# A change to a kernel

A Trainium2 kernel in raw Bass. Each change is traced through the code before it is run; then its result is given, and at the end why.

## The inputs

From the reference program:

~~~python
kernel_name = 'mk_cond_seq_d4_seqx_r4_3f8c28'
~~~

The reference program's inputs, by name, type and shape:

~~~text
x: float32 [64, 64, 256]
cond_1024: float32 [64, 256]
mask_BxS_bk1: bool [64, 64]
L0_cond_norm1_w: float32 [256]
L0_cond_film1_w: float32 [256, 512]
L0_cond_film1_b: float32 [512]
L0_cond_q_w: float32 [256, 256]
L0_cond_q_b: float32 [256]
L0_cond_k_w: float32 [256, 256]
L0_cond_k_b: float32 [256]
L0_cond_v_w: float32 [256, 256]
L0_cond_v_b: float32 [256]
L0_cond_proj_w: float32 [256, 256]
L0_cond_proj_b: float32 [256]
L0_cond_norm2_w: float32 [256]
L0_cond_film2_w: float32 [256, 512]
L0_cond_film2_b: float32 [512]
L0_cond_mlp_w1: float32 [256, 1024]
L0_cond_mlp_b1: float32 [1024]
L0_cond_mlp_w2: float32 [1024, 256]
L0_cond_mlp_b2: float32 [256]
L1_cond_g1: float32 [256]
L1_cond_g2: float32 [256]
L1_cond_w_qkv: float32 [256, 768]
L1_cond_b_qkv: float32 [768]
L1_cond_w_ao: float32 [256, 256]
L1_cond_b_ao: float32 [256]
L1_cond_w_fc: float32 [256, 2048]
L1_cond_b_fc: float32 [2048]
L1_cond_w_fo: float32 [1024, 256]
L1_cond_b_fo: float32 [256]
L1_cond_w_t1: float32 [256, 512]
L1_cond_b_t1: float32 [512]
L1_cond_w_t2: float32 [256, 1024]
L1_cond_b_t2: float32 [1024]
L2_cond_W_mod: float32 [256, 1536]
L2_cond_b_mod: float32 [1536]
L2_cond_W_qkv: float32 [256, 3072]
L2_cond_W_out: float32 [1024, 256]
L2_cond_b_out: float32 [256]
L2_cond_W1: float32 [256, 1024]
L2_cond_b1: float32 [1024]
L2_cond_W2: float32 [1024, 256]
L2_cond_b2: float32 [256]
L3_cond_qkv_w: float32 [768, 256]
L3_cond_qkv_b: float32 [768]
L3_cond_proj_w: float32 [256, 256]
L3_cond_proj_b: float32 [256]
L3_cond_fc1_w: float32 [1024, 256]
L3_cond_fc1_b: float32 [1024]
L3_cond_fc2_w: float32 [256, 1024]
L3_cond_fc2_b: float32 [256]
L3_cond_ada_w: float32 [1536, 256]
L3_cond_ada_b: float32 [1536]
~~~

## The kernel

This version passes the check below. Parts that the changes do not touch are left out, as marked.

~~~python
from contextlib import ExitStack
import numpy as np
import concourse.bass as bass
from concourse import mybir
ALU = mybir.AluOpType
ACT = mybir.ActivationFunctionType
AX = mybir.AxisListType
F32 = mybir.dt.float32
F32R = mybir.dt.float32r
U8 = mybir.dt.uint8
P = 128
S = 64
D = 256
DC = D // P
BLK = 512
SEQ = BLK // S
TILES = BLK // P
PAIRS = 8
HID = 8
HW = 17
MASKED = 4e9
CREDIT = 2
PHASES = [(kind, layer) for layer in range(4) for kind in ("attn", "mlp")]
UP = {("attn", 0): DC * 768, ("mlp", 0): DC * 1024, ("attn", 1): DC * 1280, ("mlp", 1): DC * 2048,
      ("attn", 2): DC * 3072, ("mlp", 2): DC * 1024, ("attn", 3): DC * 768, ("mlp", 3): DC * 1024}
DOWN = {(kind, layer): (8 if kind == "mlp" or layer == 2 else 2) * D for kind, layer in PHASES}
EPS = (1e-6, float(np.finfo(np.float32).eps), 1e-5, 1e-6)
SCORE_SCALE = (1 / 16, 1 / 4, 1 / 8, 1 / 4)
MOD = {("attn", 0): (0, 2, None), ("mlp", 0): (4, 6, None), ("attn", 1): (10, 8, None), ("mlp", 1): (14, 12, None),
       ("attn", 2): (18, 16, 20), ("mlp", 2): (24, 22, 26), ("attn", 3): (30, 28, 32), ("mlp", 3): (36, 34, 38)}
MODS = 40
MOD_COLS = {"film": DC * 1024, "t1": DC * 512, "mod2": DC * 1536, "mod3": DC * 1536, "t2": DC * 1024}
VEC = {}
# ... lines 34 to 36 left out
                  ("o2", 2), ("u2", 8), ("d2", 2),
                  ("q3", 2), ("k3", 2), ("v3", 2), ("o3", 2), ("u3", 8), ("d3", 2),
                  ("even", 1), ("odd", 1), ("cos", S), ("sin", S), ("ident", P)):
    VEC[_name] = (sum(n for _, n in VEC.values()), _n)
VECS = sum(n for _, n in VEC.values())
def order_of(kind, layer):
    own = lambda s, k=0: (s, k, False)
    nxt = lambda s, k=0: (s, k, True)
    norm = [nxt("stats"), nxt("norm"), nxt("turn")]
    if kind == "mlp":
        ahead = norm + [nxt("up", 0), nxt("up", 1)]
        body = []
        for k in range(2, HID):
            body += [own("up", k), own("down", k - 2)]
            if k == 3:
                body += [nxt("stats"), nxt("norm")]
        body += [nxt("turn"), own("down", 6), nxt("up", 0), own("down", 7), nxt("up", 1), own("back")]
        return ahead, body
    if layer == 0:
        ahead = norm + [nxt("q", 0), nxt("q", 1), nxt("k", 0), nxt("k", 1), nxt("v", 0), nxt("v", 1)]
        body = [own("scores"), nxt("stats"), nxt("norm"), own("even_out"), nxt("turn"), own("probs_t"), nxt("q", 0),
                own("pv"), nxt("q", 1), nxt("k", 0), own("proj"), nxt("k", 1), nxt("v", 0), nxt("v", 1), own("back")]
        return ahead, body
    if layer in (1, 3):
        ahead = norm + [nxt("q", 0), nxt("k", 0), nxt("q", 1), nxt("k", 1), nxt("v", 0), nxt("v", 1)]
        body = []
        for p in range(PAIRS):
            body += [own("scores", p)]
            body += [own("probs_t", p - 1)] if p >= 1 else []
            body += [own("pv", p - 2)] if p >= 2 else []
            body += {1: [nxt("stats")], 2: [nxt("norm")], 3: [nxt("turn")], 5: [nxt("q", 0)], 6: [nxt("k", 0)],
                     7: [nxt("q", 1)]}.get(p, [])
        body += [own("probs_t", 7), own("pv", 6), nxt("k", 1), own("pv", 7), nxt("v", 0), own("merge"), nxt("v", 1),
                 own("proj"), own("back")]
        return ahead, body
    ahead = norm + [nxt("v", j) for j in range(8)] + [nxt("q", 0), nxt("k", 0)]
    body = []
    for p in range(PAIRS):
        body += [own("scores", p)]
        body += [own("even_out", p - 1)] if p >= 1 else []
        body += [own("pv", p - 2), own("pv2", p - 2)] if p >= 2 else []
        body += [own("q", p + 1), own("k", p + 1)] if p < 7 else []
        body += [own("probs_t", p - 1)] if p >= 1 else []
        body += [own("proj", p - 3)] if p >= 3 else []
        body += {2: [nxt("stats")], 4: [nxt("norm")], 6: [nxt("turn")]}.get(p, [])
    body += [own("even_out", 7), own("pv", 6), own("proj", 5), own("pv2", 6), own("probs_t", 7), own("proj", 6),
             own("pv", 7), nxt("v", 0), own("pv2", 7)]
    body += [nxt("v", j) for j in range(1, 8)] + [own("proj", 7), nxt("q", 0), nxt("k", 0), own("back")]
    return ahead, body
def counts_of(kind, layer):
    c = dict(stats_raw=1, stats=1, mean_sq=1 if layer < 2 else 0, rstd_in=1, rstd=1, normed=1, eps_added=1, modded=2,
             h_hi=2, h=2, out_rows=2, x_done=1)
    if kind == "mlp":
        n = HID * (2 if layer == 1 else 1)
        c.update({"a_full0": 1, "a_full1": 1, "a_free0": 1, "a_free1": 1,
                  "s_full0": n // 2, "s_full1": n // 2, "s_free0": n // 2, "s_free1": n // 2,
                  "hid32": HID, "hid_hi": HID, "hid": HID, "down": HID, "gate_in": HID if layer == 1 else 0,
                  "back": 1})
        return c
    fills = {0: 8, 1: 12, 2: 26, 3: 8}[layer] // 2
    c.update({"a_full0": fills, "a_full1": fills, "a_free0": fills, "a_free1": fills})
    n = 1 if layer == 0 else PAIRS
    c.update({"s_full0": n - n // 2, "s_full1": n // 2, "s_free0": n - n // 2, "s_free1": n // 2,
              "row_max": n, "shifted": n * (2 if layer == 0 else 1), "probs": n, "t_full": n, "probs_t": n})
    if layer in (0, 2):
        c.update(row_sum=n, row_inv=n, even=n)
    if layer == 0:
        c.update(q=2, k=2, v=2, w_full=3, w_free=1, att_hi=2, att=2)
    if layer in (1, 3):
        c.update(o_full=n, o_inv=n // 2, o_free=n // 2, q=2 * 2, k=4 * 2, v=2 * 2, q32=2, w_full=3, w_free=1, att_hi=2, att=2)
    if layer == 1:
        c.update(rot_a=4, rot_b=4, k32=2)
    if layer == 3:
        c.update(masked=n, mask_k=1, mask_raw=1, mask=1)
    if layer == 2:
        c.update(q=n, k=n, v=8, pv1=n, o_full=n, o_free=n, att_hi=n, att=n, proj=n, w_full=1)
    return c
NAMES = sorted({name for ph in PHASES for name in counts_of(*ph)})
def build(nc, x_in, cond_in, mask_k_in, mask_q_in, vec_in, modw_in, weights_in, out, phases=len(PHASES)):
    batch = cond_in.shape[2]
    blocks = batch // SEQ
    tiles = blocks * TILES
    before = {name: [0] for name in NAMES}
    for ph in range(len(PHASES)):
        for name in NAMES:
            before[name].append(before[name][-1] + blocks * counts_of(*PHASES[ph]).get(name, 0))
    def n_at(name, ph, b, k):
        return b * counts_of(*PHASES[ph]).get(name, 0) + (CREDIT + before[name][ph] + k)
    with ExitStack() as ctx:
        sem = {name: ctx.enter_context(nc.semaphore(name)) for name in NAMES}
        x_loaded = ctx.enter_context(nc.semaphore("x_loaded"))
        vec_loaded = ctx.enter_context(nc.semaphore("vec_loaded"))
        modw_loaded = [ctx.enter_context(nc.semaphore(f"modw_loaded{i}")) for i in range(5)]
        mask_loaded = ctx.enter_context(nc.semaphore("mask_loaded"))
        w_staged = ctx.enter_context(nc.semaphore("w_staged"))
        w_hi_done = ctx.enter_context(nc.semaphore("w_hi_done"))
        w_ready = ctx.enter_context(nc.semaphore("w_ready"))
        consts_ready = ctx.enter_context(nc.semaphore("consts_ready"))
        keys_zeroed = ctx.enter_context(nc.semaphore("keys_zeroed"))
        zeroed = ctx.enter_context(nc.semaphore("zeroed"))
        mod_mm = ctx.enter_context(nc.semaphore("mod_mm"))
        mod_act = ctx.enter_context(nc.semaphore("mod_act"))
        mod_dve = ctx.enter_context(nc.semaphore("mod_dve"))
        waits_passed = ctx.enter_context(nc.semaphore("waits_passed"))
        stored = ctx.enter_context(nc.semaphore("stored"))
        at = [nc.sbuf_base + (-nc.sbuf_base) % 32]
        def place(name, shape, dt, where=None):
            size = int(np.prod(shape[1:])) * (1 if dt == U8 else 4)
            size += -size % 32
            offset = at[0] if where is None else where
            if where is None:
                at[0] += size
            assert offset + size <= nc.sbuf_usable_end, (name, offset, size)
            return nc.alloc_sbuf_tensor_at(name, shape, dt, offset=offset)
# ... lines 151 to 162 left out
        rstd = place("rstd", [P, TILES], F32)
        eps_t = place("eps_t", [P, 4, TILES], F32)
        half_t = place("half_t", [P, TILES], F32)
        mx = place("mx", [P, 2, SEQ], F32)
        sm = place("sm", [P, 2, SEQ], F32)
        ri = place("ri", [P, 2, SEQ], F32)
        mask_q = place("mask_q", [P, batch], F32)
        mask_q8 = place("mask_q8", [P, batch], U8)
        work = at[0]
        pb = place("pb", [P, 2, BLK], F32)
        pt = place("pt", [P, 2, BLK], F32)
        at_hi = place("at_hi", [P, 2, BLK], F32R)
        at_lo = place("at_lo", [P, 2, BLK], F32R)
# ... lines 176 to 185 left out
        for ph, (kind, layer) in enumerate(PHASES):
# ... lines 187 to 196 left out
        rot = place("rot", [P, 2, 2, BLK], F32, rot_at)
        assert free + 8192 + 16384 + 8704 + 4096 <= wb
        free3 = wa + 8 * 2048
        mask_k8 = place("mask_k8", [P, blocks * BLK], U8, free3)
        q0_sb = place("q0_sb", [P, DC, BLK], F32, free)
        v0_sb = place("v0_sb", [P, TILES, D], F32, free + 12288)
        mask_kf = place("mask_kf", [P, BLK], F32, free3 + 4096)
        mask_b = place("mask_b", [P, BLK], F32, free3 + 6144)
        v2_sb = place("v2_sb", [P, TILES, 1024], F32, wb + 32768)
        modw = place("modw", [P, sum(MOD_COLS.values())], F32, wb)
        cond = place("cond", [P, DC, batch], F32, work)
        cond_silu = place("cond_silu", [P, DC, batch], F32, work + 512)
        t1_g = place("t1_g", [P, DC, batch], F32, work + 1024)
        t1_h = place("t1_h", [P, DC, batch], F32, work + 1536)
        psum = ctx.enter_context(nc.psum_tensor("psum", [P, 8, 512], F32))
        A_BANK, S_BANK, T_BANK, O_BANK, W_BANK = 0, 2, 4, 5, 6
        acc_a = [psum[:, A_BANK + i, :] for i in range(2)]
        scores = [psum[:, S_BANK + i, :] for i in range(2)]
# ... lines 215 to 217 left out
        mlp_back = psum[:, T_BANK:T_BANK + 2, :]
        def col(name, k=0, n=1):
            o = VEC[name][0] + k
            return vec[:, o:o + n]
        ident = col("ident", 0, P)
        def by_seq(ap):
            return ap.rearrange("p (b k) -> p b k", k=S)
        def over_tokens(per_seq):
            return per_seq.unsqueeze(2).to_broadcast([per_seq.shape[0], per_seq.shape[1], S])
        def modulation(slot, c, b):
            return over_tokens(mod[:, slot + c, bass.ds(b * SEQ, SEQ)])
        def run_blocks(eng, ph, stage_of):
            ahead, body = order_of(*PHASES[ph])
            for s, k, _ in ahead:
                stage_of(ph, s, k, 0)
            with eng.Fori(0, blocks - 1) as i:
                for s, k, is_next in body:
                    stage_of(ph, s, k, i + 1 if is_next else i)
            for s, k, is_next in body:
                if not is_next:
                    stage_of(ph, s, k, blocks - 1)
        def a_slot(ph, s, k):
            layer = PHASES[ph][1]
            if s == "turn":
                return k
            if layer == 0:
                return {"q": 2, "k": 4, "v": 6}[s] + k
            if layer == 3:
                return {"q": 2 + 2 * k, "k": 3 + 2 * k, "v": 6 + k}[s]
            if layer == 1:
                return {"q": 2 + 4 * k, "k": 4 + 4 * k, "v": 10 + k}[s]
            return {"v": 2 + k, "q": 10 + 2 * k, "k": 11 + 2 * k}[s]
        def wait_alone(eng, semaphore, value):
            eng.wait_ge(semaphore, value)
            eng.sem_inc(waits_passed, 1)
        def last_h_reader(ph, b):
            if PHASES[ph][0] == "mlp":
                return sem["s_full1"], n_at("s_full1", ph, b, 0)
            return sem["a_full1"], n_at("a_full1", ph, b, 0)
        block = ctx.enter_context(nc.Block())
        @block.sync
        def _(sp):
# ... lines 260 to 267 left out
            sp.dma_start(xres[:, :, :], x_in.rearrange("t p d -> p t d")).then_inc(x_loaded, 16)
            sp.dma_start(mask_q8[:, :], mask_q_in).then_inc(mask_loaded, 16)
            for ph in range(phases):
                cols = (UP[PHASES[ph]] + DOWN[PHASES[ph]]) // blocks
# ... lines 272 to 289 left out
        def _(pe):
# ... lines 291 to 296 left out
            def mod_product(name, rhs, banks):
                n_out = MOD_COLS[name] // DC // P
                for m in range(n_out):
                    dst = psum[:, banks + m // 8, (m % 8) * batch:(m % 8) * batch + batch]
                    for kc in range(DC):
                        w = woff[name] + kc * (MOD_COLS[name] // DC) + m * P
                        ins = nc.tensor.matmul(dst, modw[:, w:w + P], rhs[:, kc, :], start=kc == 0, stop=kc == DC - 1)
                ins.then_inc(mod_mm, 1)
# ... lines 305 to 316 left out
            def weight(ph, part, kc, o, n=P):
                key = PHASES[ph]
                if part == "up":
                    c = kc * (UP[key] // DC) + o
                else:
                    c = UP[key] + kc * D + o
                return w_hi[ph][:, c:c + n], w_lo[ph][:, c:c + n]
            def project(dst, pairs, start=True, stop=True):
                for j, ((s_hi, s_lo), (m_hi, m_lo)) in enumerate(pairs):
                    nc.tensor.matmul(dst, s_lo, m_hi, start=start and j == 0, stop=False)
                    nc.tensor.matmul(dst, s_hi, m_lo, start=False, stop=False)
                    ins = nc.tensor.matmul(dst, s_hi, m_hi, start=False, stop=stop and j == len(pairs) - 1)
                return ins
            def fill_a(ph, b, n):
                pe.wait_ge(sem[f"a_free{n % 2}"], n_at(f"a_free{n % 2}", ph, b, n // 2))
                return acc_a[n % 2]
            def up_rows(ph, b, n, o):
                ins = project(fill_a(ph, b, n), [(weight(ph, "up", kc, o), (h_hi[:, kc, :], h_lo[:, kc, :]))
                                                 for kc in range(DC)])
                ins.then_inc(sem[f"a_full{n % 2}"], 1)
            def stage_of(ph, s, k, b):
# ... lines 338 to 401 left out
                    pe.wait_ge(sem["probs_t"], n_at("probs_t", ph, b, k))
# ... lines 403 to 406 left out
                    pe.wait_ge(sem["probs_t"], n_at("probs_t", ph, b, 1))
# ... lines 408 to 415 left out
                    pe.wait_ge(sem["probs_t"], n_at("probs_t", ph, b, k + 1))
# ... lines 417 to 430 left out
                        pe.wait_ge(sem["probs_t"], n_at("probs_t", ph, b, k + 1))
# ... lines 432 to 457 left out
                    ins.then_inc(sem["proj"], 1)
# ... lines 459 to 476 left out
                elif s == "down":
# ... lines 478 to 480 left out
                    for m in range(DC):
                        ins = project(wide[:, m, :], [(weight(ph, "down", k, m * P), (hid_hi[:, slot, :], hid_lo[:, slot, :]))],
                                      start=k == 0, stop=k == HID - 1)
                    ins.then_inc(sem["down"], 1)
                elif s == "back":
                    pe.wait_ge(sem["out_rows"], n_at("out_rows", ph, b, 2))
# ... lines 487 to 489 left out
                    for t in range(TILES):
                        for m in range(DC):
                            o = (t % 2) * D + m * P
                            ins = nc.tensor.transpose(dst[:, t // 2, o:o + P], y[:, m, t * P:(t + 1) * P], ident)
                    ins.then_inc(sem["back" if kind == "mlp" else "w_full"], 1)
            for ph in range(phases):
                pe.wait_ge(sem["x_done"], n_at("x_done", ph, 0, 1))
                pe.wait_ge(w_ready, sum((UP[PHASES[q]] + DOWN[PHASES[q]]) // part_of(q, blocks) for q in range(ph + 1)))
                run_blocks(pe, ph, stage_of)
        @block.scalar
        def _(act):
# ... lines 501 to 503 left out
            for kc in range(DC):
                nc.scalar.activation(t1_g[:, kc, :], psum[:, 1, (2 + kc) * batch:(3 + kc) * batch], ACT.Silu,
                                     bias=col("t1_b", 2 + kc)).then_inc(mod_act, 1)
            def stage_of(ph, s, k, b):
                kind, layer = PHASES[ph]
                c, j, slot = k // 4, k % 4, k % 2
                if s == "turn":
                    for m in range(DC):
                        act.wait_ge(sem["modded"], n_at("modded", ph, b, m + 1))
                        act.wait_ge(*last_h_reader(ph, b))
                        nc.scalar.activation(h_hi[:, m, :], hm[:, m, :], ACT.Copy).then_inc(sem["h_hi"], 1)
                elif s in ("q", "k", "v") and kind == "attn":
                    n = a_slot(ph, s, k)
                    full, fre = sem[f"a_full{n % 2}"], sem[f"a_free{n % 2}"]
                    src = acc_a[n % 2]
                    if layer == 0:
# ... lines 520 to 524 left out
                        else:
                            act.wait_ge(sem["s_full0"], n_at("s_full0", ph, b, 0))
                            dst = q0_sb if s == "q" else kk
                            nc.scalar.activation(dst[:, k, :], src, ACT.Identity, bias=col(f"{s}0", k)).then_inc(fre, 1)
                        act.wait_ge(fre, n_at(f"a_free{n % 2}", ph, b, n // 2 + 1))
                        act.sem_inc(sem[s], 1)
# ... lines 531 to 571 left out
                        act.wait_ge(sem["q32"], n_at("q32", ph, b, k + 1))
# ... lines 573 to 595 left out
                    nc.scalar.activation(pt[:, slot, :], probs_tp, ACT.Copy).then_inc(sem["probs_t"], 1)
# ... lines 597 to 608 left out
                    act.wait_ge(sem["proj"], n_at("proj", ph, b, k - 1))
# ... lines 610 to 630 left out
                    act.wait_ge(sem["down"], n_at("down", ph, b, k - 1))
                    nc.scalar.activation(hid_hi[:, slot, :], hid32[:, slot, :], ACT.Copy).then_inc(sem["hid_hi"], 1)
                elif s == "down" and k == HID - 1 and layer in (0, 1):
                    act.wait_ge(sem["down"], n_at("down", ph, b, HID))
                    act.wait_ge(sem["back"], n_at("back", ph, b, 0))
# ... lines 636 to 644 left out
        def _(dve):
            dve.wait_ge(vec_loaded, 32)
            def mod_bias(slots, first, n):
                nc.vector.tensor_tensor(mod[:, first:first + n, :],
                                        slots.rearrange("p (n b) -> p n b", b=batch)[:, 0:n, :],
                                        col("mod_b", first, n).unsqueeze(2).to_broadcast([P, n, batch]),
                                        ALU.add).then_inc(mod_dve, 1)
            def mod_scale(slot, norm):
                for c in range(DC):
                    ap = mod[:, slot + c, :]
                    if norm is None:
                        nc.vector.tensor_scalar(ap, ap, 1.0, None, ALU.add).then_inc(consts_ready, 1)
                    else:
                        nc.vector.tensor_scalar(ap, ap, 1.0, col("norm", norm + c), ALU.add, ALU.mult).then_inc(consts_ready, 1)
            dve.wait_ge(mod_act, 3)
            for kc in range(DC):
                nc.vector.scalar_tensor_tensor(t1_h[:, kc, :], psum[:, 1, kc * batch:(kc + 1) * batch], col("t1_b", kc),
                                               t1_g[:, kc, :], ALU.add, ALU.mult).then_inc(consts_ready, 1)
            dve.wait_ge(consts_ready, 2)
            dve.sem_inc(mod_dve, 1)
# ... lines 665 to 671 left out
            mod_bias(psum[:, 6, 0:full], 36, 4)
            for layer in range(4):
                nc.vector.memset(eps_t[:, layer, :], EPS[layer]).then_inc(mod_dve, 1)
            nc.vector.memset(half_t[:, :], -0.5).then_inc(mod_dve, 1)
            dve.wait_ge(mask_loaded, 16)
            dve.wait_ge(x_loaded, 16)
            nc.vector.tensor_copy(mask_q[:, :], mask_q8[:, :]).then_inc(mod_dve, 1)
            nc.vector.memset(pb[:, :, :], 0.0).then_inc(mod_dve, 1)
            dve.wait_ge(mod_dve, 1 + 6 + 5 + 1 + 1)
            for ph, norm in ((0, 0), (1, 2), (2, 4), (3, 6), (4, None), (5, None), (6, None), (7, None)):
                mod_scale(MOD[PHASES[ph]][0], norm)
            dve.wait_ge(consts_ready, 2 + 16)
            dve.sem_inc(sem["x_done"], 1)
            def stage_of(ph, s, k, b):
                kind, layer = PHASES[ph]
                c, j, slot = k // 4, k % 4, k % 2
                scale, shift, gate = MOD[PHASES[ph]]
                if s == "stats":
# ... lines 690 to 693 left out
                    for t in range(TILES):
                        ins = nc.vector.bn_aggr(mv[:, t, :], st[:, t, :])
                    ins.then_inc(sem["stats"], 1)
                    dve.wait_ge(sem["stats"], n_at("stats", ph, b, 1))
                    if layer < 2:
                        nc.vector.tensor_tensor(ms[:, :], mv[:, :, 0], mv[:, :, 0], ALU.mult).then_inc(sem["mean_sq"], 1)
                        dve.wait_ge(sem["mean_sq"], n_at("mean_sq", ph, b, 1))
                        nc.vector.tensor_tensor(ms[:, :], ms[:, :], mv[:, :, 1], ALU.add).then_inc(sem["rstd_in"], 1)
                    else:
                        nc.vector.tensor_copy(ms[:, :], mv[:, :, 1]).then_inc(sem["rstd_in"], 1)
# ... lines 704 to 712 left out
                elif s == "turn":
                    for m in range(DC):
                        n = n_at(f"a_full{m}", ph, b, 1)
                        dve.wait_ge(sem[f"a_full{m}"], n)
                        nc.vector.tensor_tensor(by_seq(hm[:, m, :]), by_seq(acc_a[m]), modulation(scale, m, b),
                                                ALU.mult).then_inc(sem[f"a_free{m}"], 1)
                    for m in range(DC):
                        dve.wait_ge(sem[f"a_free{m}"], n_at(f"a_free{m}", ph, b, 1))
                        nc.vector.tensor_tensor(by_seq(hm[:, m, :]), by_seq(hm[:, m, :]), modulation(shift, m, b),
                                                ALU.add).then_inc(sem["modded"], 1)
                    for m in range(DC):
                        dve.wait_ge(sem["h_hi"], n_at("h_hi", ph, b, m + 1))
                        nc.vector.tensor_tensor(h_lo[:, m, :], hm[:, m, :], h_hi[:, m, :].bitcast(F32),
                                                ALU.subtract).then_inc(sem["h"], 1)
                elif s in ("q", "k") and layer == 1:
                    n = a_slot(ph, s, k)
                    which = 0 if s == "q" else 1
# ... lines 730 to 734 left out
                    for u, (bias, tab, cnt) in enumerate(((f"{s}1", "cos", "rot_a"), (f"{s}s1", "sin", "rot_b"))):
                        dve.wait_ge(sem[f"a_full{u}"], n_at(f"a_full{u}", ph, b, n // 2 + 1))
                        nc.vector.scalar_tensor_tensor(by_seq(rot[:, which, u, :]), by_seq(acc_a[u]), col(bias, k),
                                                       col(tab, 0, S).unsqueeze(1).to_broadcast([P, SEQ, S]),
                                                       ALU.add, ALU.mult).then_inc(sem[cnt], 1)
                        dve.wait_ge(sem[cnt], n_at(cnt, ph, b, nth))
                        dve.sem_inc(sem[f"a_free{u}"], 1)
                elif s == "q" and layer == 3:
                    n = a_slot(ph, s, k)
                    dve.wait_ge(sem[f"a_full{n % 2}"], n_at(f"a_full{n % 2}", ph, b, n // 2 + 1))
                    dve.wait_ge(sem["q"], n_at("q", ph, b, 2 * k))
                    dve.wait_ge(sem["mask_k"], n_at("mask_k", ph, b, 1))
                    nc.vector.scalar_tensor_tensor(rot[:, 0, 0, :], acc_a[n % 2], col("q3", k), mask_kf[:, :],
                                                   ALU.add, ALU.mult).then_inc(sem["q32"], 1)
                    dve.wait_ge(sem["q32"], n_at("q32", ph, b, k + 1))
                    dve.sem_inc(sem[f"a_free{n % 2}"], 1)
                elif s == "scores" and layer == 0:
                    dve.wait_ge(sem["s_full0"], n_at("s_full0", ph, b, 1))
                    sc = scores[0][:, 0:TILES * S].rearrange("p (t k) -> p t k", k=S)
# ... lines 754 to 756 left out
                    for g in range(2):
                        rows = slice(g * S, (g + 1) * S)
                        ap = pb[rows, 0, :].rearrange("p (t g k) -> p t g k", g=2, k=S)[:, :, g, :]
                        nc.vector.tensor_tensor(ap, sc[rows], over_tokens(mx[rows, 0, 0:TILES]),
                                                ALU.subtract).then_inc(sem["shifted"], 1)
                    dve.wait_ge(sem["shifted"], n_at("shifted", ph, b, 2))
                    dve.sem_inc(sem["s_free0"], 1)
                elif s == "scores":
                    sc = by_seq(scores[slot])
                    dst = by_seq(pb[:, slot, :])
                    dve.wait_ge(sem[f"s_full{slot}"], n_at(f"s_full{slot}", ph, b, k // 2 + 1))
                    dve.wait_ge(sem["t_full"], n_at("t_full", ph, b, k - 1))
                    if layer == 3:
                        if k == 0:
                            dve.wait_ge(sem["mask"], n_at("mask", ph, b, 1))
                        nc.vector.tensor_tensor(pb[:, slot, :].rearrange("p (r w) -> p r w", w=P),
                                                scores[slot].rearrange("p (r w) -> p r w", w=P),
                                                mask_b[:, j * P:(j + 1) * P].unsqueeze(1).to_broadcast([P, 4, P]),
                                                ALU.add).then_inc(sem["masked"], 1)
                        dve.wait_ge(sem["masked"], n_at("masked", ph, b, k + 1))
                        dve.sem_inc(sem[f"s_free{slot}"], 1)
                        sc = dst
                    nc.vector.tensor_reduce(mx[:, slot, :], sc, AX.X, ALU.max).then_inc(sem["row_max"], 1)
                    dve.wait_ge(sem["row_max"], n_at("row_max", ph, b, k + 1))
                    nc.vector.tensor_tensor(dst, sc, over_tokens(mx[:, slot, :]), ALU.subtract).then_inc(sem["shifted"], 1)
                    if layer != 3:
                        dve.wait_ge(sem["shifted"], n_at("shifted", ph, b, k + 1))
                        dve.sem_inc(sem[f"s_free{slot}"], 1)
                elif s == "even_out":
# ... lines 786 to 788 left out
                    else:
                        src, n = by_seq(pb[:, slot, :]), SEQ
                    nc.vector.tensor_reduce(sm[:, slot, 0:n], src, AX.X, ALU.add).then_inc(sem["row_sum"], 1)
                    dve.wait_ge(sem["row_sum"], n_at("row_sum", ph, b, k + 1))
                    dve.wait_ge(sem["even"], n_at("even", ph, b, k - 1))
# ... lines 794 to 838 left out
                elif gate is not None and ((s == "proj" and (layer == 3 or k == PAIRS - 1)) or (s == "down" and k == HID - 1)):
                    if kind == "mlp":
                        dve.wait_ge(sem["down"], n_at("down", ph, b, HID))
                        dve.wait_ge(sem["back"], n_at("back", ph, b, 0))
                    elif layer == 3:
                        dve.wait_ge(sem["w_full"], n_at("w_full", ph, b, 2))
                    else:
                        dve.wait_ge(sem["proj"], n_at("proj", ph, b, PAIRS))
                    bias = ("d" if kind == "mlp" else "o") + str(layer)
                    for m in range(DC):
                        nc.vector.scalar_tensor_tensor(by_seq(y[:, m, :]), by_seq(wide[:, m, :]), col(bias, m),
                                                       modulation(gate, m, b), ALU.add, ALU.mult).then_inc(sem["out_rows"], 1)
                elif s == "back":
                    if kind == "mlp":
                        dve.wait_ge(sem["back"], n_at("back", ph, b, 1))
                        src = mlp_back
                    else:
# ... lines 856 to 858 left out
                    xs = xres[:, bass.ds(b * TILES, TILES), :].rearrange("p (w t) d -> p w (t d)", w=2)
                    nc.vector.tensor_tensor(xs, xs, src, ALU.add).then_inc(sem["x_done"], 1)
            for ph in range(phases):
                if ph and PHASES[ph][0] == "attn":
                    layer = PHASES[ph][1]
                    dve.wait_ge(sem["x_done"], n_at("x_done", ph, 0, 1))
                    if layer in (1, 3):
                        nc.vector.memset(vb[:, :, :, :], 0.0).then_inc(zeroed, 1)
                        dve.wait_ge(zeroed, 1 if layer == 1 else 4)
                        for g in range(2):
                            rows = slice(g * S, (g + 1) * S)
                            nc.vector.memset(vb[rows, :, g, :].rearrange("p t (r w) -> p t r w", w=HW)[:, :, :, HW - 1],
                                             1.0).then_inc(zeroed, 1)
                dve.wait_ge(sem["x_done"], n_at("x_done", ph, 0, 1))
                run_blocks(dve, ph, stage_of)
        @block.gpsimd
        def _(pool):
            shares = [0]
            def split_static(ph, i, part):
                shares[0] += 1
                pool.wait_ge(w_staged, 16 * shares[0])
                nc.gpsimd.tensor_copy(w_hi[ph][:, i * part:(i + 1) * part], stage[:, 0:part]).then_inc(w_hi_done, 1)
                pool.wait_ge(w_hi_done, shares[0])
                nc.gpsimd.tensor_tensor(w_lo[ph][:, i * part:(i + 1) * part], stage[:, 0:part],
                                        w_hi[ph][:, i * part:(i + 1) * part].bitcast(F32), ALU.subtract).then_inc(w_ready, 1)
            def split_next(ph, b):
                if ph + 1 >= phases:
                    return
                nxt = ph + 1
                cols = (UP[PHASES[nxt]] + DOWN[PHASES[nxt]]) // blocks
                parts = -(-cols // 1024)
                part = cols // parts
                done = sum((UP[PHASES[q]] + DOWN[PHASES[q]]) // part_of(q, blocks) for q in range(nxt))
                for u in range(parts):
                    n = b * parts + (done + u + 1)
                    where = bass.ds(b * cols + u * part, part)
                    pool.wait_ge(w_staged, n * 16)
                    nc.gpsimd.tensor_copy(w_hi[nxt][:, where], stage[:, 0:part]).then_inc(w_hi_done, 1)
                    pool.wait_ge(w_hi_done, n)
                    nc.gpsimd.tensor_tensor(w_lo[nxt][:, where], stage[:, 0:part], w_hi[nxt][:, where].bitcast(F32),
                                            ALU.subtract).then_inc(w_ready, 1)
            part0 = part_of(0, blocks)
            for i in range((UP[PHASES[0]] + DOWN[PHASES[0]]) // part0):
                split_static(0, i, part0)
            def stage_of(ph, s, k, b):
                kind, layer = PHASES[ph]
                slot = k % 2
                if s == "stats":
                    pool.wait_ge(sem["rstd_in"], n_at("rstd_in", ph, b, 1))
                    nc.gpsimd.tensor_tensor(ms[:, :], ms[:, :], eps_t[:, layer, :], ALU.add).then_inc(sem["eps_added"], 1)
                    pool.wait_ge(sem["eps_added"], n_at("eps_added", ph, b, 1))
                    nc.gpsimd.tensor_tensor(rstd[:, :], ms[:, :], half_t[:, :], ALU.pow).then_inc(sem["rstd"], 1)
                    if layer == 3 and kind == "attn":
                        pool.wait_ge(sem["q32"], n_at("q32", ph, b, 0))
                        nc.gpsimd.tensor_copy(mask_kf[:, :], mask_k8[:, bass.ds(b * BLK, BLK)]).then_inc(sem["mask_k"], 1)
                elif s == "q" and k == 1 and layer == 3:
                    pool.wait_ge(sem["masked"], n_at("masked", ph, b, 0))
                    wait_alone(pool, sem["mask_k"], n_at("mask_k", ph, b, 1))
                    nc.gpsimd.tensor_scalar(mask_b[:, :], mask_kf[:, :], 1.0, MASKED, ALU.subtract, ALU.mult).then_inc(sem["mask_raw"], 1)
                    pool.wait_ge(sem["mask_raw"], n_at("mask_raw", ph, b, 1))
                    nc.gpsimd.tensor_tensor(by_seq(mask_b[:, :]), by_seq(mask_b[:, :]),
                                            over_tokens(mask_q[:, bass.ds(b * SEQ, SEQ)]), ALU.mult).then_inc(sem["mask"], 1)
                elif s in ("q", "k") and layer == 1:
                    which = 0 if s == "q" else 1
                    pool.wait_ge(sem["rot_b"], n_at("rot_b", ph, b, 2 * k + which + 1))
                    if s == "q":
                        nc.gpsimd.tensor_tensor(rot[:, 0, 0, :], rot[:, 0, 0, :], rot[:, 0, 1, :], ALU.add).then_inc(sem["q32"], 1)
                    else:
                        nc.gpsimd.tensor_tensor(rot[:, 1, 0, :], rot[:, 1, 0, :], rot[:, 1, 1, :], ALU.add).then_inc(sem["k32"], 1)
                elif s == "even_out":
                    pool.wait_ge(sem["row_inv"], n_at("row_inv", ph, b, k + 1))
                    if layer == 0:
                        ap = pb[:, 0, :].rearrange("p (t k) -> p t k", k=P)
                        inv = ri[:, 0, 0:TILES].unsqueeze(2).to_broadcast([P, TILES, P])
                    else:
                        ap, inv = by_seq(pb[:, slot, :]), over_tokens(ri[:, slot, :])
                    nc.gpsimd.tensor_tensor(ap, ap, inv, ALU.mult).then_inc(sem["even"], 1)
                elif s == "back":
                    split_next(ph, b)
            for ph in range(phases):
                pool.wait_ge(sem["x_done"], n_at("x_done", ph, 0, 1))
                if PHASES[ph] in (("attn", 1), ("attn", 3)):
                    nc.gpsimd.memset(kx[:, :, :, :, :], 0.0).then_inc(keys_zeroed, 1)
                if PHASES[ph] == ("attn", 3):
                    pool.wait_ge(mask_loaded, 32)
                run_blocks(pool, ph, stage_of)
def part_of(ph, blocks):
    cols = (UP[PHASES[ph]] + DOWN[PHASES[ph]]) // blocks
    return cols // -(-cols // 1024)
def rows_first(w):
    return w.reshape(-1, P, w.shape[1]).transpose(1, 0, 2)
def lay_out(i):
    x = np.ascontiguousarray(i["x"])
    batch = x.shape[0]
    cond = np.ascontiguousarray(rows_first(np.ascontiguousarray(i["cond_1024"].T)))
    mask = np.ascontiguousarray(i["mask_BxS_bk1"])
    swap = np.arange(D).reshape(-1, 2)[:, ::-1].reshape(-1)
    heads = np.arange(D).reshape(8, 2, 16).transpose(1, 0, 2).reshape(-1)
    def weights(up, down):
        return np.concatenate([rows_first(up).reshape(P, -1), rows_first(down).reshape(P, -1)], axis=1)
    q1, k1, v1 = (i["L1_cond_w_qkv"][:, n * D:(n + 1) * D] for n in range(3))
# ... lines 960 to 972 left out
    def cols(v):
        return v.reshape(-1, P).T
# ... lines 975 to 1004 left out
def kernel(**inputs):
    import concourse.bacc as _bacc
    from concourse.bass_utils import run_bass_kernel_spmd as _run
    arrays, batch = lay_out({n: np.asarray(a) for n, a in inputs.items()})
    nc = _bacc.Bacc("TRN2", target_bir_lowering=False, num_devices=1, dynamic_dma_scratch_size=2048)
    dram, sent = {}, {}
    for name, a in arrays.items():
        sent[f"in_{name}_dram"] = a
        dram[name] = nc.dram_tensor(f"in_{name}_dram", a.shape, mybir.dt.from_np(a.dtype), kind="ExternalInput").ap()
    out = nc.dram_tensor("out_0_dram", (batch * S // P, P, D), F32, kind="ExternalOutput").ap()
# ... lines 1015 to 1018 left out
PHASE_LIMIT = len(PHASES)
~~~

## The check

Each version is built for the chip and then run in the instruction-level simulator with its race detector on. The run must end, and the outputs must be finite and agree with the reference within bounds. A version can fail by a data race, a semaphore race, a deadlock, NaN or inf, wrong values, a read of memory that it has not written, or a refusal by the build. The simulator fills memory that was never written with NaN and refuses most reads of bytes that still belong to an earlier tile. The race detector takes semaphore waits and drains, with what follows from them, as order. Queue order serves between TensorE's matmuls and transposes, except in the row-tile case below; on another engine it does not order a compute instruction's write after an earlier compute instruction's read, whatever the distance. It also counts as data races, when nothing orders them, two engines on one PSUM bank and 32-partition quadrant, reads included; two matmuls from different row tiles of one tiling mode into one bank and quadrant; and two Pool instructions in which different Q7 cores both read or both write the same 16 partitions, the cores being counted from each operand's start partition. A wait on an engine's compute instruction covers its earlier compute instructions. Most reads of SBUF or PSUM bytes last written under another tensor's name are refused, padding included.

## Change 1, to the kernel above

~~~diff
--- before.py
+++ after.py
@@ -40,49 +40,47 @@
     VEC[_name] = (sum(n for _, n in VEC.values()), _n)
 VECS = sum(n for _, n in VEC.values())
 def order_of(kind, layer):
-    own = lambda s, k=0: (s, k, False)
-    nxt = lambda s, k=0: (s, k, True)
-    norm = [nxt("stats"), nxt("norm"), nxt("turn")]
+    prev = lambda s, k=0: (s, k, -1)
+    own = lambda s, k=0: (s, k, 0)
+    nxt = lambda s, k=0: (s, k, 1)
     if kind == "mlp":
-        ahead = norm + [nxt("up", 0), nxt("up", 1)]
-        body = []
-        for k in range(2, HID):
-            body += [own("up", k), own("down", k - 2)]
-            if k == 3:
-                body += [nxt("stats"), nxt("norm")]
-        body += [nxt("turn"), own("down", 6), nxt("up", 0), own("down", 7), nxt("up", 1), own("back")]
-        return ahead, body
+        return [own("up", 2), own("share"), prev("back"), own("down", 0), own("up", 3), own("down", 1), nxt("stats"),
+                own("up", 4), own("down", 2), nxt("norm"), own("up", 5), own("down", 3), nxt("turn"),
+                own("up", 6), own("down", 4), own("up", 7), own("down", 5), nxt("split"), own("down", 6),
+                nxt("up", 0), own("down", 7), nxt("up", 1)]
     if layer == 0:
-        ahead = norm + [nxt("q", 0), nxt("q", 1), nxt("k", 0), nxt("k", 1), nxt("v", 0), nxt("v", 1)]
-        body = [own("scores"), nxt("stats"), nxt("norm"), own("even_out"), nxt("turn"), own("probs_t"), nxt("q", 0),
-                own("pv"), nxt("q", 1), nxt("k", 0), own("proj"), nxt("k", 1), nxt("v", 0), nxt("v", 1), own("back")]
-        return ahead, body
+        return [own("scores"), nxt("stats"), own("v", 0), nxt("norm"), own("v", 1), own("share"), nxt("turn"),
+                own("even_out"), prev("proj"), own("probs_t"), nxt("split"), prev("back"), nxt("q", 0), own("pv"),
+                nxt("q", 1), nxt("k", 0), nxt("k", 1)]
     if layer in (1, 3):
-        ahead = norm + [nxt("q", 0), nxt("k", 0), nxt("q", 1), nxt("k", 1), nxt("v", 0), nxt("v", 1)]
-        body = []
-        for p in range(PAIRS):
-            body += [own("scores", p)]
-            body += [own("probs_t", p - 1)] if p >= 1 else []
-            body += [own("pv", p - 2)] if p >= 2 else []
-            body += {1: [nxt("stats")], 2: [nxt("norm")], 3: [nxt("turn")], 5: [nxt("q", 0)], 6: [nxt("k", 0)],
-                     7: [nxt("q", 1)]}.get(p, [])
-        body += [own("probs_t", 7), own("pv", 6), nxt("k", 1), own("pv", 7), nxt("v", 0), own("merge"), nxt("v", 1),
-                 own("proj"), own("back")]
-        return ahead, body
-    ahead = norm + [nxt("v", j) for j in range(8)] + [nxt("q", 0), nxt("k", 0)]
-    body = []
-    for p in range(PAIRS):
-        body += [own("scores", p)]
-        body += [own("even_out", p - 1)] if p >= 1 else []
-        body += [own("pv", p - 2), own("pv2", p - 2)] if p >= 2 else []
-        body += [own("q", p + 1), own("k", p + 1)] if p < 7 else []
-        body += [own("probs_t", p - 1)] if p >= 1 else []
+        return [own("scores", 0), prev("probs_t", 7), own("q", 1), prev("pv", 6), own("share"),
+                own("scores", 1), own("probs_t", 0), own("v", 0), prev("pv", 7), own("v", 1), nxt("stats"),
+                own("scores", 2), own("probs_t", 1), prev("merge"), own("k", 1), own("pv", 0), nxt("norm"),
+                own("scores", 3), own("probs_t", 2), prev("proj"), own("pv", 1), nxt("turn"),
+                own("scores", 4), own("probs_t", 3), prev("back"), own("pv", 2), nxt("split"),
+                own("scores", 5), own("probs_t", 4), own("pv", 3), nxt("q", 0),
+                own("scores", 6), own("probs_t", 5), own("pv", 4), nxt("k", 0),
+                own("scores", 7), own("probs_t", 6), own("pv", 5)]
+    body = [own("scores", 0), prev("even_out", 7), own("q", 1), own("k", 1), prev("pv", 6), prev("pv2", 6),
+            prev("probs_t", 7), prev("proj", 5), own("v", 0), prev("pv", 7), prev("pv2", 7), own("v", 1),
+            own("scores", 1), own("even_out", 0), prev("proj", 6), own("v", 2), own("v", 3), own("share"),
+            own("q", 2), own("k", 2), own("probs_t", 0), own("v", 4), prev("proj", 7), own("v", 5), own("v", 6),
+            own("v", 7), prev("back")]
+    for p in range(2, PAIRS):
+        body += [own("scores", p), own("even_out", p - 1), own("pv", p - 2), own("pv2", p - 2)]
+        body += [own("q", p + 1), own("k", p + 1)] if p < 7 else [nxt("q", 0), nxt("k", 0)]
+        body += [own("probs_t", p - 1)]
         body += [own("proj", p - 3)] if p >= 3 else []
-        body += {2: [nxt("stats")], 4: [nxt("norm")], 6: [nxt("turn")]}.get(p, [])
-    body += [own("even_out", 7), own("pv", 6), own("proj", 5), own("pv2", 6), own("probs_t", 7), own("proj", 6),
-             own("pv", 7), nxt("v", 0), own("pv2", 7)]
-    body += [nxt("v", j) for j in range(1, 8)] + [own("proj", 7), nxt("q", 0), nxt("k", 0), own("back")]
-    return ahead, body
+        body += {2: [nxt("stats")], 3: [nxt("norm")], 5: [nxt("turn")], 6: [nxt("split")]}.get(p, [])
+    return body
+def fills_of(kind, layer):
+    body = order_of(kind, layer)
+    fills = [("turn", 0), ("turn", 1)]
+    for off in (1, 0, -1):
+        for s, k, o in body:
+            if o == off and s in ("q", "k", "v"):
+                fills += [(s, k)] * (2 if layer == 1 and s != "v" else 1)
+    return fills
 def counts_of(kind, layer):
     c = dict(stats_raw=1, stats=1, mean_sq=1 if layer < 2 else 0, rstd_in=1, rstd=1, normed=1, eps_added=1, modded=2,
              h_hi=2, h=2, out_rows=2, x_done=1)
@@ -107,7 +105,7 @@
     if layer == 1:
         c.update(rot_a=4, rot_b=4, k32=2)
     if layer == 3:
-        c.update(masked=n, mask_k=1, mask_raw=1, mask=1)
+        c.update(masked=n)
     if layer == 2:
         c.update(q=n, k=n, v=8, pv1=n, o_full=n, o_free=n, att_hi=n, att=n, proj=n, w_full=1)
     return c
@@ -166,7 +164,6 @@
         mx = place("mx", [P, 2, SEQ], F32)
         sm = place("sm", [P, 2, SEQ], F32)
         ri = place("ri", [P, 2, SEQ], F32)
-        mask_q = place("mask_q", [P, batch], F32)
         mask_q8 = place("mask_q8", [P, batch], U8)
         work = at[0]
         pb = place("pb", [P, 2, BLK], F32)
@@ -200,8 +197,7 @@
         mask_k8 = place("mask_k8", [P, blocks * BLK], U8, free3)
         q0_sb = place("q0_sb", [P, DC, BLK], F32, free)
         v0_sb = place("v0_sb", [P, TILES, D], F32, free + 12288)
-        mask_kf = place("mask_kf", [P, BLK], F32, free3 + 4096)
-        mask_b = place("mask_b", [P, BLK], F32, free3 + 6144)
+        mask_bad = place("mask_bad", [P, blocks * BLK], U8, free3 + 4096)
         v2_sb = place("v2_sb", [P, TILES, 1024], F32, wb + 32768)
         modw = place("modw", [P, sum(MOD_COLS.values())], F32, wb)
         cond = place("cond", [P, DC, batch], F32, work)
@@ -227,26 +223,20 @@
         def modulation(slot, c, b):
             return over_tokens(mod[:, slot + c, bass.ds(b * SEQ, SEQ)])
         def run_blocks(eng, ph, stage_of):
-            ahead, body = order_of(*PHASES[ph])
-            for s, k, _ in ahead:
-                stage_of(ph, s, k, 0)
-            with eng.Fori(0, blocks - 1) as i:
-                for s, k, is_next in body:
-                    stage_of(ph, s, k, i + 1 if is_next else i)
-            for s, k, is_next in body:
-                if not is_next:
-                    stage_of(ph, s, k, blocks - 1)
+            body = order_of(*PHASES[ph])
+            def iteration(i):
+                for s, k, off in body:
+                    if 0 <= i + off < blocks:
+                        stage_of(ph, s, k, i + off)
+            iteration(-1)
+            iteration(0)
+            with eng.Fori(1, blocks - 1) as i:
+                for s, k, off in body:
+                    stage_of(ph, s, k, i + off)
+            iteration(blocks - 1)
+            iteration(blocks)
         def a_slot(ph, s, k):
-            layer = PHASES[ph][1]
-            if s == "turn":
-                return k
-            if layer == 0:
-                return {"q": 2, "k": 4, "v": 6}[s] + k
-            if layer == 3:
-                return {"q": 2 + 2 * k, "k": 3 + 2 * k, "v": 6 + k}[s]
-            if layer == 1:
-                return {"q": 2 + 4 * k, "k": 4 + 4 * k, "v": 10 + k}[s]
-            return {"v": 2 + k, "q": 10 + 2 * k, "k": 11 + 2 * k}[s]
+            return fills_of(*PHASES[ph]).index((s, k))
         def wait_alone(eng, semaphore, value):
             eng.wait_ge(semaphore, value)
             eng.sem_inc(waits_passed, 1)
@@ -507,7 +497,7 @@
             def stage_of(ph, s, k, b):
                 kind, layer = PHASES[ph]
                 c, j, slot = k // 4, k % 4, k % 2
-                if s == "turn":
+                if s == "split":
                     for m in range(DC):
                         act.wait_ge(sem["modded"], n_at("modded", ph, b, m + 1))
                         act.wait_ge(*last_h_reader(ph, b))
@@ -675,9 +665,8 @@
             nc.vector.memset(half_t[:, :], -0.5).then_inc(mod_dve, 1)
             dve.wait_ge(mask_loaded, 16)
             dve.wait_ge(x_loaded, 16)
-            nc.vector.tensor_copy(mask_q[:, :], mask_q8[:, :]).then_inc(mod_dve, 1)
             nc.vector.memset(pb[:, :, :], 0.0).then_inc(mod_dve, 1)
-            dve.wait_ge(mod_dve, 1 + 6 + 5 + 1 + 1)
+            dve.wait_ge(mod_dve, 1 + 6 + 5 + 1)
             for ph, norm in ((0, 0), (1, 2), (2, 4), (3, 6), (4, None), (5, None), (6, None), (7, None)):
                 mod_scale(MOD[PHASES[ph]][0], norm)
             dve.wait_ge(consts_ready, 2 + 16)
@@ -720,6 +709,7 @@
                         dve.wait_ge(sem[f"a_free{m}"], n_at(f"a_free{m}", ph, b, 1))
                         nc.vector.tensor_tensor(by_seq(hm[:, m, :]), by_seq(hm[:, m, :]), modulation(shift, m, b),
                                                 ALU.add).then_inc(sem["modded"], 1)
+                elif s == "split":
                     for m in range(DC):
                         dve.wait_ge(sem["h_hi"], n_at("h_hi", ph, b, m + 1))
                         nc.vector.tensor_tensor(h_lo[:, m, :], hm[:, m, :], h_hi[:, m, :].bitcast(F32),
@@ -743,8 +733,7 @@
                     n = a_slot(ph, s, k)
                     dve.wait_ge(sem[f"a_full{n % 2}"], n_at(f"a_full{n % 2}", ph, b, n // 2 + 1))
                     dve.wait_ge(sem["q"], n_at("q", ph, b, 2 * k))
-                    dve.wait_ge(sem["mask_k"], n_at("mask_k", ph, b, 1))
-                    nc.vector.scalar_tensor_tensor(rot[:, 0, 0, :], acc_a[n % 2], col("q3", k), mask_kf[:, :],
+                    nc.vector.scalar_tensor_tensor(rot[:, 0, 0, :], acc_a[n % 2], col("q3", k), mask_k8[:, bass.ds(b * BLK, BLK)],
                                                    ALU.add, ALU.mult).then_inc(sem["q32"], 1)
                     dve.wait_ge(sem["q32"], n_at("q32", ph, b, k + 1))
                     dve.sem_inc(sem[f"a_free{n % 2}"], 1)
@@ -767,12 +756,10 @@
                     dve.wait_ge(sem[f"s_full{slot}"], n_at(f"s_full{slot}", ph, b, k // 2 + 1))
                     dve.wait_ge(sem["t_full"], n_at("t_full", ph, b, k - 1))
                     if layer == 3:
-                        if k == 0:
-                            dve.wait_ge(sem["mask"], n_at("mask", ph, b, 1))
-                        nc.vector.tensor_tensor(pb[:, slot, :].rearrange("p (r w) -> p r w", w=P),
-                                                scores[slot].rearrange("p (r w) -> p r w", w=P),
-                                                mask_b[:, j * P:(j + 1) * P].unsqueeze(1).to_broadcast([P, 4, P]),
-                                                ALU.add).then_inc(sem["masked"], 1)
+                        nc.vector.scalar_tensor_tensor(pb[:, slot, :].rearrange("p (r w) -> p r w", w=P),
+                                                       mask_bad[:, bass.ds(b * BLK + j * P, P)].unsqueeze(1).to_broadcast([P, 4, P]),
+                                                       -MASKED, scores[slot].rearrange("p (r w) -> p r w", w=P),
+                                                       ALU.mult, ALU.add).then_inc(sem["masked"], 1)
                         dve.wait_ge(sem["masked"], n_at("masked", ph, b, k + 1))
                         dve.sem_inc(sem[f"s_free{slot}"], 1)
                         sc = dst
@@ -862,9 +849,14 @@
                 if ph and PHASES[ph][0] == "attn":
                     layer = PHASES[ph][1]
                     dve.wait_ge(sem["x_done"], n_at("x_done", ph, 0, 1))
+                    if layer == 3:
+                        dve.wait_ge(mask_loaded, 32)
+                        nc.vector.tensor_tensor(by_seq(mask_bad[:, :]), over_tokens(mask_q8[:, :]), by_seq(mask_k8[:, :]),
+                                                ALU.is_gt).then_inc(zeroed, 1)
+                        dve.wait_ge(zeroed, 4)
                     if layer in (1, 3):
                         nc.vector.memset(vb[:, :, :, :], 0.0).then_inc(zeroed, 1)
-                        dve.wait_ge(zeroed, 1 if layer == 1 else 4)
+                        dve.wait_ge(zeroed, 1 if layer == 1 else 5)
                         for g in range(2):
                             rows = slice(g * S, (g + 1) * S)
                             nc.vector.memset(vb[rows, :, g, :].rearrange("p t (r w) -> p t r w", w=HW)[:, :, :, HW - 1],
@@ -908,16 +900,6 @@
                     nc.gpsimd.tensor_tensor(ms[:, :], ms[:, :], eps_t[:, layer, :], ALU.add).then_inc(sem["eps_added"], 1)
                     pool.wait_ge(sem["eps_added"], n_at("eps_added", ph, b, 1))
                     nc.gpsimd.tensor_tensor(rstd[:, :], ms[:, :], half_t[:, :], ALU.pow).then_inc(sem["rstd"], 1)
-                    if layer == 3 and kind == "attn":
-                        pool.wait_ge(sem["q32"], n_at("q32", ph, b, 0))
-                        nc.gpsimd.tensor_copy(mask_kf[:, :], mask_k8[:, bass.ds(b * BLK, BLK)]).then_inc(sem["mask_k"], 1)
-                elif s == "q" and k == 1 and layer == 3:
-                    pool.wait_ge(sem["masked"], n_at("masked", ph, b, 0))
-                    wait_alone(pool, sem["mask_k"], n_at("mask_k", ph, b, 1))
-                    nc.gpsimd.tensor_scalar(mask_b[:, :], mask_kf[:, :], 1.0, MASKED, ALU.subtract, ALU.mult).then_inc(sem["mask_raw"], 1)
-                    pool.wait_ge(sem["mask_raw"], n_at("mask_raw", ph, b, 1))
-                    nc.gpsimd.tensor_tensor(by_seq(mask_b[:, :]), by_seq(mask_b[:, :]),
-                                            over_tokens(mask_q[:, bass.ds(b * SEQ, SEQ)]), ALU.mult).then_inc(sem["mask"], 1)
                 elif s in ("q", "k") and layer == 1:
                     which = 0 if s == "q" else 1
                     pool.wait_ge(sem["rot_b"], n_at("rot_b", ph, b, 2 * k + which + 1))
@@ -933,14 +915,12 @@
                     else:
                         ap, inv = by_seq(pb[:, slot, :]), over_tokens(ri[:, slot, :])
                     nc.gpsimd.tensor_tensor(ap, ap, inv, ALU.mult).then_inc(sem["even"], 1)
-                elif s == "back":
+                elif s == "share":
                     split_next(ph, b)
             for ph in range(phases):
                 pool.wait_ge(sem["x_done"], n_at("x_done", ph, 0, 1))
                 if PHASES[ph] in (("attn", 1), ("attn", 3)):
                     nc.gpsimd.memset(kx[:, :, :, :, :], 0.0).then_inc(keys_zeroed, 1)
-                if PHASES[ph] == ("attn", 3):
-                    pool.wait_ge(mask_loaded, 32)
                 run_blocks(pool, ph, stage_of)
 def part_of(ph, blocks):
     cols = (UP[PHASES[ph]] + DOWN[PHASES[ph]]) // blocks
~~~

### Trace

Step 1. The hunks in order.
- `order_of`: returns one list with offsets -1, 0, 1. It moves stages in every phase, and adds `share`, `split` and `fills_of`.
- `counts_of`: layer 3 keeps only `masked`; `mask_k`, `mask_raw` and `mask` go.
- Buffers: `mask_q`, `mask_kf` and `mask_b` go; `mask_bad` (U8, `blocks * BLK`) comes at `free3 + 4096`.
- `run_blocks`: `iteration(-1)`, `iteration(0)`, a loop from 1 to blocks-2, `iteration(blocks - 1)`, `iteration(blocks)`.
- `a_slot`: an index into `fills_of`, which selects bank 0 or 1 and the counts of `a_full*` and `a_free*`.
- ACT: `h_hi` is written in `split`. DVE: one `mod_dve` increment fewer, `h_lo` in `split`, `q3` reads `mask_k8`, layer-3 scores use `mask_bad`, and `mask_bad` is made at the phase start with `zeroed`.
- Pool: mask work goes, `split_next` runs at `share`, and the `mask_loaded` wait goes.

Step 2. `run_blocks`. For offset +1, block 0 runs in `iteration(-1)`, block 1 in `iteration(0)`, block i+1 in the loop, and the last one, blocks-1, at i = blocks-2. For offset -1, block 0 runs at i = 1 and block blocks-1 at `iteration(blocks)`. Every stage runs once per block; the guard `0 <= i + off < blocks` closes both ends.

Step 3. Constants. `mod_dve` had one `sem_inc`, 6 by the passing constant, 4 + 1 memsets, the mask copy and the `pb` memset. Removing the copy makes 1 + 6 + 5 + 1, as written. `zeroed`: layer 1 makes 1 + 2 = 3, the comparison 4, the memset 5. Both waits agree. Waits on `mod_dve` by other engines, if any, are left out.

Step 4. Mask meaning. Before: (k-1)*4e9*q, which is -4e9 only for q = 1, k = 0. Now: `is_gt` of q over k is 1 in that same case, times `-MASKED`. The values agree. The writer waits for `mask_loaded` 32 and for the previous phase's `x_done`, then waits `zeroed` 4 before any reader on its own engine. All reads of `mask_bad` are of that name. The operands are SBUF U8 with one PSUM tensor, legal for DVE, since only one tensor input is in PSUM. With 8 blocks `mask_k8` is 4096 bytes and `mask_bad` ends at `free3 + 8192`, where `mask_b` ended. The removed Pool waits guarded only removed instructions.

Step 5. Is the fill numbering the order in time? `fills_of` lists turn, then offset 1, then offset 0. That is true only if all own fills of block b are issued before `nxt("turn")`.
- Layer 0: v0, v1, then nxt turn, q0, q1, k0, k1. Slots: q 2, 3, k 4, 5, v 6, 7. This agrees.
- Layer 1: q1 6-7, v0 8, v1 9, k1 10-11, all before nxt turn at scores 3; q0 2-3 and k0 4-5 follow. The pairs start even, as `a_full{u}` demands, and 12 fills make 6 per bank.
- Layer 3: q0 2, k0 3, q1 4, v0 5, v1 6, k1 7; total 8. Own k1 precedes nxt turn.

Step 6. Layer 2. Slots: turn 0, 1; q0 2, k0 3; q1 4, k1 5; v0 6, v1 7, v2 8, v3 9; q2 10, k2 11; v4-v7 12-15; q3 16, k3 17; q4 18, k4 19; q5 20, k5 21; q6 22, k6 23; q7 24, k7 25. There are 26 fills, 13 per bank, equal to `counts_of`. In time, p = 5 appends `own("q", 6), own("k", 6)`, then by `5: [nxt("turn")]` the turn of block b+1. Only p = 6 appends `own("q", 7), own("k", 7)`. So the turn of b+1 comes before slots 24 and 25 of b. The old body had turn at p = 6, after q7 and k7.

Step 7. Run it for b = 0, with B = CREDIT plus the counts before phase ("attn", 2). In `iteration(0)`, up to p = 5, even slots 0 to 22 have been filled and freed: `a_free0` is B + 12, and `a_free1` likewise. Next is turn with b = 1. A fill by `fill_a(ph, 1, 0)` waits `n_at("a_free0", ph, 1, 0)` = 13 + B. The missing increment is the evacuation of q7 of block 0, whose product stands behind turn in the TensorE stream. TensorE would wait for ever there.

Step 8. Is it certain that turn on TensorE passes `fill_a`? Its branch is among the left-out lines. The printed DVE branch reads `acc_a[m]`, increments `a_free{m}` and waits `n_at(f"a_full{m}", ph, b, 1)` = B + 14 for b = 1, so turn is counted as slots 0 and 1 of the next block. When turn has been produced, `a_full0` is at most B + 13. DVE therefore needs q7's fill too. If turn had no `fill_a` wait, q7 would pass its own `a_free0` wait (B + 12) and write bank 0 over the unread turn data, giving wrong values or a race. With the helper that owns these banks, the two engines stop: TensorE on `a_free0`, DVE on `a_full0`. A wait met early is not possible, since no other stage of block 0 adds to these counts.

Step 9. Could an earlier phase fail first? In layer 1, own v0 is produced before prev pv 7. ACT may have to hold `vb` until that product is done, but pv 7 depends on `probs_t` 7, which comes earlier in the list, so no cycle shows. The ACT lines are left out. `split` overwrites `h_hi` after `last_h_reader`, and own k1 stands before it.

Step 10. MLP phases. The last own readers of h are up 7, issued before `nxt("split")`, and `s_full1` of the previous block is reachable. `prev("back")` precedes `own("down", 0)`, and its guards on the T banks are left out in part. No cycle appears from the printed lines.

Step 11. `share`. Counts in `split_next` depend only on b, and share runs once per block in order. The phase start waits `x_done` of the whole previous phase, so the old weights' readers are finished.

Step 12. Weighing. The one firm finding is layer 2's turn before q7 and k7, against a numbering that puts it after them. It occurs on every schedule from the first body of that phase. The likely form is a deadlock between TensorE at `a_free0` and DVE at `a_full0`; a race on bank 0 is the lesser alternative if the hidden turn branch does not wait. The forecast is a hang in phase ("attn", 2).

Verdict before the run: it deadlocks (chance of passing: 5 in 100).

### Result

The version deadlocked.

~~~text
DeadlockException: Deadlock detected!
simulate(): machine quiescent with 28 timeline(s) still parked — deadlock:
  core 0 I-11578: parked on SemWait { wait: SyncWait { sync_type: semaphore, id: 102, ant_name: Some("a_full0"), wait_mode: sem_ge_imm, wait_value: Some(112), wait_reg: None }, receive_overhead_ns: 7 }
  core 0 I-13591: parked on SemWait { wait: SyncWait { sync_type: semaphore, id: 134, ant_name: Some("row_inv"), wait_mode: sem_ge_imm, wait_value: Some(16), wait_reg: None }, receive_overhead_ns: 35 }
  core 0 I-257: parked on SemWait { wait: SyncWait { sync_type: semaphore, id: 161, ant_name: Some("w_ready"), wait_mode: sem_ge_imm, wait_value: Some(42), wait_reg: None }, receive_overhead_ns: 0 }
  core 0 I-3497: parked on SemWait { wait: SyncWait { sync_type: semaphore, id: 100, ant_name: Some("a_free0"), wait_mode: sem_ge_imm, wait_value: Some(111), wait_reg: None }, receive_overhead_ns: 29 }
[cut]
~~~

## Trying a fix

Steps 6 and 7 found this. With 8 blocks B is 98: the wait for 111 on `a_free0` is slot 0 of block 1, and 112 on `a_full0` is its reader. The repair must issue q7 and k7 before that turn, with split after it.

~~~diff
--- before.py
+++ after.py
@@ -72,5 +72,5 @@
         body += [own("probs_t", p - 1)]
         body += [own("proj", p - 3)] if p >= 3 else []
-        body += {2: [nxt("stats")], 3: [nxt("norm")], 5: [nxt("turn")], 6: [nxt("split")]}.get(p, [])
+        body += {2: [nxt("stats")], 3: [nxt("norm")], 6: [nxt("turn"), nxt("split")]}.get(p, [])
     return body
 def fills_of(kind, layer):
~~~

At p = 6, q7 and k7 now take slots 24 and 25 before the next block's turn takes 0 and 1, so `fills_of` matches issue order. Split still precedes the next q0, and k7 meets its reader wait. No count or space changes. The remaining risk is a hidden fault in layer 2's moved v0 or drain, or in layer 3's new mask code, whose ACT and TensorE partners are partly left out. Chance of passing: 77 in 100.

The patched version passed the check.

The pass confirms that q7 and k7 ahead of the next turn close the deadlock, and the check finds none of the hidden faults the forecast feared; the patched version was not run on a chip. It cures the fault, because issue order again matches `fills_of`. It gives up the distance between turn and split in layer 2: the turn comes one step of p later, directly before split. Moving norm or stats was not needed.

## Why change 1 failed

A counted wait names a fill by its number, and each engine takes its stream in order. So a fill that is numbered later but issued earlier than another fill of the same bank waits for a release that stands behind it. The rule comes from the code: in-order streams and counted waits. Before the change, layer 2 put `6: [nxt("turn")]` after `own("q", p + 1), own("k", p + 1)`, and the numbers of `a_slot` agreed with that order. A chip would hang too (not run), since the Trainium skill's hang page names unsatisfiable semaphore waits as a cause.

The trace in hindsight. Steps 6 to 8 decided it, and they hold. Step 8 left open whether the hidden turn branch of TensorE waits through `fill_a`; the parked wait on `a_free0` settles that it waits, so the bank 0 race falls away. The stop in block 1's turn also shows that the run got past layers 0 and 1 without a deadlock. Steps 9 and 10 rested partly on left-out ACT and guard lines; the pass of the patched version bears them out, as well as the mask code of steps 3 and 4, which it leaves as the change wrote it.

To carry over. When stages of a software-pipelined body are moved and buffer slots are numbered by a separate list, check for every layer that the issue order of each buffer's fills, the next block's included, matches that numbering.
